# A change to a kernel

A Trainium2 kernel in Tile for eight cores. Each change is traced through the code before it is run; then its result is given, and at the end why.

## The inputs

From the reference program:

~~~python
kernel_name = 'mk_vit_tower_d1_tok_img768_r4_e8acd8'
~~~

The reference program's inputs, by name, type and shape, before any split over the cores:

~~~text
x: bfloat16 [64, 3, 224, 224]
L0_tok_freq_weight_h: bfloat16 [16]
L0_tok_freq_weight_w: bfloat16 [9]
L0_tok_proj_w: bfloat16 [192, 432]
L0_tok_proj_b: bfloat16 [192]
L0_tok_cls_token: bfloat16 [1, 1, 192]
L0_tok_position_embeddings: bfloat16 [1, 197, 192]
L0_attn_A_re: bfloat16 [192, 64]
L0_attn_A_im: bfloat16 [192, 64]
L0_attn_B_mat: bfloat16 [192, 64]
L0_attn_C_mat: bfloat16 [192, 64]
L0_attn_delta: bfloat16 [192]
L0_ffn_router_w: bfloat16 [192, 8]
L0_ffn_w_gate: bfloat16 [8, 192, 192]
L0_ffn_w_up: bfloat16 [8, 192, 192]
L0_ffn_w_down: bfloat16 [8, 192, 192]
L0_ffn_ws_gate: bfloat16 [192, 768]
L0_ffn_ws_up: bfloat16 [192, 768]
L0_ffn_ws_down: bfloat16 [768, 192]
L0_ffn_sg_w: bfloat16 [192, 1]
L0_ffn_sg_b: bfloat16 [1]
~~~

## The kernel

This version passes the check below. Parts that the changes do not touch are left out, as marked.

~~~python
import math
import ml_dtypes
import numpy as np
from concourse import bass, mybir
from concourse.libnrt import PhysicalAddress, get_dma_mask_from_physical, logical_to_physical_core_id
BF = mybir.dt.bfloat16
F32 = mybir.dt.float32
I32 = mybir.dt.int32
U32 = mybir.dt.uint32
A = mybir.AluOpType
ACTF = mybir.ActivationFunctionType
CORES = ("core_a", "core_b", "hbm")
GROUPS = [list(range(8))]
NB = 8
NP = 99
D = 192
# ... lines 17 to 27 left out
def _consts():
# ... lines 29 to 37 left out
    fw = np.concatenate([co, -si], axis=2) * valid[:, :, None, None]
    fw_ = fw.reshape(NP, -1)
    w = np.full((2, NP), 2.0 / n)
    w[0, 0] = w[1, NP - 1] = 1.0 / n
    ic = np.concatenate([co * w, -si * w], axis=2) * valid[:, :, None, None]
    c["fwic"] = _bf(np.concatenate([fw_, ic.transpose(3, 2, 1, 0).reshape(NP, -1)], axis=1))
# ... lines 44 to 51 left out
    kh, kw = np.arange(16)[:, None, None, None], np.arange(9)[None, :, None, None]
    ph, pw = np.arange(16)[None, None, :, None], np.arange(16)[None, None, None, :]
    g = np.cos(2 * np.pi * ((kh * ph + kw * pw) % 16) / 16) / 16
# ... lines 55 to 68 left out
    phs = np.concatenate(
        [
            np.broadcast_to(-0.25 * im, (128, 32)),
            np.broadcast_to(0.25 * im, (128, 7)),
            np.broadcast_to(0.25 + 0.25 * im, (128, 7)),
# ... lines 74 to 78 left out
    c["lp"] = np.ascontiguousarray(
        np.concatenate(
            [np.broadcast_to(lv, (128, 48)), phs, np.broadcast_to(np.arange(8.0), (128, 8))], axis=1
# ... lines 82 to 84 left out
def kernel(tc, ins, outs):
    nc = tc.nc
    ins = {k: v[tuple(slice(None) for _ in v.shape)] for k, v in ins.items()}
    out = outs[0]
    V, S, T, Pq = nc.vector, nc.scalar, nc.tensor, nc.gpsimd
    con = {k: nc.inline_tensor(v, name=f"c_{k}") for k, v in _consts().items()}
    from contextlib import ExitStack
    with ExitStack() as es:
        cp = es.enter_context(tc.sbuf_pool(name="cp", bufs=1))
        wk = es.enter_context(tc.sbuf_pool(name="wk", bufs=2))
        pa = es.enter_context(tc.psum_pool(name="pa", bufs=2))
        psa = es.enter_context(tc.psum_pool(name="psa", bufs=4))
        psy = es.enter_context(tc.psum_pool(name="psy", bufs=1))
        early = ExitStack()
        ep = early.enter_context(tc.sbuf_pool(name="ep", bufs=1))
        x = ins["x"]
        nat = ep.tile([24, 4, 2, 64], BF, name="nat")
        xh = ep.tile([112, 3, 3584], BF, name="xh")
        cb = cp.tile([128, 344], BF, name="cb")
        dlt = ep.tile([128, 24], BF, name="dlt")
        lp = cp.tile([128, 104], F32, name="lp")
        def ld(eng, o, i):
            eng.dma_start(out=o, in_=i)
        def ldnat(eng, i):
            src = ins[("L0_attn_A_re", "L0_attn_A_im", "L0_attn_B_mat", "L0_attn_C_mat")[i]]
            ld(eng, nat[:, i], src.unsqueeze(1).broadcast_to([24, 2, 64]))
        ld(nc.sync, lp[:], con["lp"][:, :])
# ... lines 112 to 115 left out
        ld(nc.sync, cb[:], con["cb"][:, :])
        ld(nc.scalar, dlt[:], ins["L0_attn_delta"][:].partition_broadcast(128))
        for c in range(3):
            ld(nc.sync, xh[:, c, :], x[:, c].rearrange("b (n p) w -> b n (p w)", n=14))
        idn = cb[:, 0:128]
        sel = cb[0:16, 128:344].rearrange("p (a b) -> p a b", a=3)
        io8 = lp[0:NP, 96:104]
# ... lines 123 to 126 left out
        ld(nc.gpsimd, pwn[:], ins["L0_tok_proj_w"].rearrange("(k p) f -> p k f", k=2))
        ld(nc.gpsimd, fwh[:, 0:1], ins["L0_tok_freq_weight_h"].unsqueeze(1))
        ld(nc.gpsimd, fwh[0:9, 1:2], ins["L0_tok_freq_weight_w"].unsqueeze(1))
        ld(nc.gpsimd, gm[:], con["g"][:, :].rearrange("p (a b) -> p a b", a=2))
        posb = cp.tile([NP, 2, D], F32, name="posb")
        posn = ep.tile([NP, 2, D], BF, name="posn")
        clsn = ep.tile([1, D], BF, name="clsn")
        pbb = ep.tile([NP, D], BF, name="pbb")
        pe = ins["L0_tok_position_embeddings"]
        V.memset(posn[:], 0.0)
        ld(nc.gpsimd, posn[0:98], pe[0, 0:196, :].rearrange("(p c) e -> p c e", c=2))
        ld(nc.gpsimd, posn[98:99, 0, :], pe[0, 196:197, :])
        ld(nc.gpsimd, clsn[:], ins["L0_tok_cls_token"][0])
        ld(nc.gpsimd, pbb[:], ins["L0_tok_proj_b"][:].partition_broadcast(NP))
        kd = ep.tile([64, 7, 4, NP], BF, name="kd")
        ld(nc.scalar, kd[:], con["kd"][:, :].rearrange("p (a b c) -> p a b c", a=7, b=4))
        fwic = cp.tile([NP, 2, 792], BF, name="fwic")
        ld(nc.sync, fwic[:], con["fwic"][:, :].rearrange("p (a b) -> p a b", a=2))
        fw = fwic[:, 0].rearrange("p (a b c) -> p a b c", a=2, b=4)
        ic = fwic[:, 1].rearrange("p (a b c) -> p a b c", a=4, b=2)
        rw = cp.tile([96, 2, 9], BF, name="rw")
        sgb = cp.tile([NP, 1], BF, name="sgb")
        ld(nc.scalar, rw[:, :, 0:8], ins["L0_ffn_router_w"].rearrange("(k p) e -> p k e", k=2))
        ld(nc.scalar, rw[:, :, 8:9], ins["L0_ffn_sg_w"].rearrange("(k p) e -> p k e", k=2))
        ld(nc.scalar, sgb[:], ins["L0_ffn_sg_b"][:].partition_broadcast(NP))
        wsg = cp.tile([96, 2, 768], BF, name="wsg")
        wsu = cp.tile([96, 2, 768], BF, name="wsu")
        wsd = cp.tile([128, 6, D], BF, name="wsd")
        weg = cp.tile([96, 2, 8, D], BF, name="weg")
        weu = cp.tile([96, 2, 8, D], BF, name="weu")
        wed = cp.tile([128, 12, D], BF, name="wed")
        ld(nc.sync, wsg[:], ins["L0_ffn_ws_gate"].rearrange("(k p) h -> p k h", k=2))
        ld(nc.sync, wsu[:], ins["L0_ffn_ws_up"].rearrange("(k p) h -> p k h", k=2))
        ld(nc.sync, wsd[:], ins["L0_ffn_ws_down"].rearrange("(m p) d -> p m d", p=128))
        every = cp.tile([NP, 8, 4, 24], BF, name="every")
        mine = ep.tile([NP, 4, 24], BF, name="mine")
        def tt(o, a, b, op, eng=V):
            eng.tensor_tensor(out=o, in0=a, in1=b, op=op)
        xt = cp.tile([128, 6, NB, 198], BF, name="xt")
        V.memset(xt[:, :, :, 0:1], 0.0)
        V.memset(xt[:, :, :, 197:198], 0.0)
        def reorder(c, eng):
            xr_ = ep.tile([112, 14, 256], BF, name="xr_", bufs=3)
            eng.tensor_copy(
                xr_[:].rearrange("p nw (ph pw) -> p nw ph pw", ph=16),
                xh[:, c, :].rearrange("p (ph nw pw) -> p nw ph pw", ph=16, nw=14),
            )
            return xr_
        def patch(c, xr_, engs):
            for n in range(4):
                hh, wh = n // 2, n % 2
                tps = psa.tile([128, 7, 112], BF, name="ps")
                for nw in range(7):
                    T.transpose(tps[:, nw, :], xr_[:, 7 * wh + nw, 128 * hh : 128 * hh + 128], idn[0:112, 0:112])
                dst = xt[:, 2 * c + hh, :, 1:197].rearrange("p b (h w) -> p b h w", w=14)[:, :, :, 7 * wh : 7 * wh + 7]
                sv = tps[:].rearrange("p w (b h) -> p b h w", b=8)
                if engs[n] is S:
                    S.copy(dst, sv)
                else:
                    engs[n].tensor_copy(dst, sv)
        with tc.manual_schedule():
            tp = psa.tile([128, 4, 24], BF, name="ps")
            for i in range(4):
                T.transpose(tp[:, i, :], nat[:, i].rearrange("p a b -> p (a b)"), idn[0:24, 0:24])
            pr = ep.tile([128, 4, 24], F32, name="pr")
            V.tensor_copy(pr[:], tp[:])
            dl = ep.tile([128, 24], F32, name="dl")
            V.tensor_copy(dl[:], dlt[:])
            sm = ep.tile([128, 16, 24], F32, name="sm")
            are, aim, bm, cm = (pr[:, i, :] for i in range(4))
            dr, di = sm[:, 0], sm[:, 1]
            tt(dr, dl[:], are, A.mult)
            V.scalar_tensor_tensor(out=di, in0=dl[:], scalar=1.0 / (2 * math.pi), in1=aim, op0=A.mult, op1=A.mult)
            th = ep.tile([128, 24, 48], F32, name="th")
            t2 = ep.tile([128, 24, 48], F32, name="t2")
            sn = th
            ex = ep.tile([128, 24, 39], F32, name="ex")
            MAGIC = 12582912.0
            ND = 16
            def angles(eng, d0, d1):
                n = d1 - d0
                o, o2 = th[:, d0:d1], t2[:, d0:d1]
                tt(o, di[:, d0:d1].unsqueeze(2).broadcast_to([128, n, 48]), lp[:, 0:48].unsqueeze(1).broadcast_to([128, n, 48]), A.mult, eng)
                tt(o, o, lp[:, 48:96].unsqueeze(1).broadcast_to([128, n, 48]), A.add, eng)
                eng.tensor_scalar(out=o2, in0=o, scalar1=MAGIC, scalar2=MAGIC, op0=A.add, op1=A.subtract)
                tt(o, o, o2, A.subtract, eng)
            tt(ex[:], dr.unsqueeze(2).broadcast_to([128, 24, 39]), lp[:, 0:39].unsqueeze(1).broadcast_to([128, 24, 39]), A.mult)
            S.activation(out=ex[:], in_=ex[:], func=ACTF.Exp)
            warm = ep.tile([128, 1], F32, name="warm")
            S.activation(out=warm[:], in_=lp[:, 0:1], func=ACTF.Silu)
            angles(Pq, ND, 24)
            angles(V, 0, ND)
            S.activation(out=sn[:], in_=th[:], func=ACTF.Sin, scale=6.283185)
            fps = psa.tile([72, 4], F32, name="ps")
            T.matmul(fps[:, 0:1], lhsT=sel[:, 0, :], rhs=fwh[:, 0:1], start=True, stop=True)
            T.matmul(fps[:, 1:2], lhsT=sel[:, 1, :], rhs=fwh[:, 0:1], start=True, stop=True)
            T.matmul(fps[:, 2:3], lhsT=sel[:, 2, :], rhs=fwh[:, 1:2], start=True, stop=True)
            pc = ep.tile([72, 3, 2, D], BF, name="pc")
            pps = []
            for hh in range(2):
                pp = psa.tile([72, 3, D], BF, name="ps")
                for c in range(3):
                    for e in range(2):
                        T.transpose(
                            pp[:, c, 96 * e : 96 * e + 96],
                            pwn[:, e, c * 144 + hh * 72 : c * 144 + hh * 72 + 72],
                            idn[0:96, 0:96],
                        )
                pps.append(pp)
            for hh in range(2):
                S.copy(pc[:, :, hh, :], pps[hh][:])
            hot = psy.tile([128, 344], F32, name="y0")
            for _ in range(20):
                T.matmul(hot[:], lhsT=idn, rhs=cb[:], start=True, stop=True)
            q, q2, w1, w2 = sm[:, 4], sm[:, 5], sm[:, 10], sm[:, 11]
            fs = ep.tile([72, 4], F32, name="fs")
            gh = ep.tile([72, 2, 2, 256], BF, name="gh")
            V.tensor_copy(fs[:, 0:3], fps[:, 0:3])
            tt(q, are, are, A.mult)
            V.tensor_scalar(out=fs[:, 0:2], in0=fs[:, 0:2], scalar1=fs[:, 2:3], scalar2=None, op0=A.mult)
            tt(q2, aim, aim, A.mult)
            for hh in range(2):
                V.tensor_scalar(out=gm[:, hh], in0=gm[:, hh], scalar1=fs[:, hh : hh + 1], scalar2=None, op0=A.mult)
            tt(q, q, q2, A.add)
            V.tensor_copy(gh[:, 0], gm[:])
            V.reciprocal(q, q)
            tt(gh[:, 1], gm[:], gh[:, 0], A.subtract)
            tt(q2, bm, cm, A.mult)
            xr0 = reorder(0, V)
            xr1 = reorder(1, Pq)
            tt(q, q, q2, A.mult)
            we = cp.tile([128, 6, D], BF, name="we")
            for kc in range(6):
                wp = psa.tile([128, D], F32, name="ps")
                for n, (hh, s_) in enumerate(((0, 0), (0, 1), (1, 0), (1, 1))):
                    T.matmul(
                        wp[:],
                        lhsT=gh[:, s_, hh, 128 * (kc % 2) : 128 * (kc % 2) + 128],
                        rhs=pc[:, kc // 2, hh, :],
                        start=(n == 0),
# ... lines 267 to 272 stand in the diff
            ar, ai, cr, ci, u1, u2 = (sm[:, i] for i in (2, 3, 6, 7, 8, 9))
            tt(ar, ex[:, :, 1], sn[:, :, 46], A.mult)
            tt(ai, ex[:, :, 1], sn[:, :, 47], A.mult)
            tt(xx[:], ex[:, :, 32:39], sn[:, :, 32:39], A.mult)
            V.tensor_scalar(out=ar, in0=ar, scalar1=-1.0, scalar2=None, op0=A.add)
            tt(u2, ai, aim, A.mult)
            tt(w1, ai, are, A.mult)
            tt(yy[:], ex[:, :, 32:39], sn[:, :, 39:46], A.mult)
            tt(u1, ar, are, A.mult)
            tt(w2, ar, aim, A.mult)
            tt(e2[:, 0:12], ex[:, 0:12, 0:32], sn[:, 0:12, 0:32], A.mult)
            tt(u1, u1, u2, A.add)
            tt(w1, w1, w2, A.subtract)
            tt(e2[:, 12:24], ex[:, 12:24, 0:32], sn[:, 12:24, 0:32], A.mult)
            tt(cr, u1, q, A.mult)
            tt(ci, w1, q, A.mult)
            tt(xx[:], xx[:], cr.unsqueeze(2).broadcast_to([128, 24, 7]), A.mult)
# ... lines 290 to 300 stand in the diff
                gz(j)
# ... lines 302 to 308 stand in the diff
                    T.matmul(kf[:, q_, :], lhsT=kd[:, l1, q_, :], rhs=ks[:, :, l1], start=(l1 == 0), stop=(l1 == 6))
            V.tensor_copy(mine[:], kf[:])
            with tc.collective(replica_groups=GROUPS, shared_outs=[every[:]], sems=1) as cc:
                (recv,) = cc.sems
# ... lines 313 to 540 stand in the diff
~~~

## The check

Each version is built for the chip and then run in the instruction-level simulator with its race detector on. The run must end, and the outputs must be finite and agree with the reference within bounds. A version can fail by a data race, a semaphore race, a deadlock, NaN or inf, wrong values, a read of memory that it has not written, or a refusal by the build. The simulator fills memory that was never written with NaN and refuses most reads of bytes that still belong to an earlier tile. Tile gives a tile its slot at its first write; tiles of one tag take their slots in the order in which the code first writes them, while other ready work may be reordered; a deadlock over slots is found when the kernel is built. The race detector takes semaphore waits and drains, with what follows from them, as order. Queue order serves between TensorE's matmuls and transposes, except in the row-tile case below; on another engine it does not order a compute instruction's write after an earlier compute instruction's read, whatever the distance. It also counts as data races, when nothing orders them, two engines on one PSUM bank and 32-partition quadrant, reads included; two matmuls from different row tiles of one tiling mode into one bank and quadrant; and two Pool instructions in which different Q7 cores both read or both write the same 16 partitions, the cores being counted from each operand's start partition. A wait on an engine's compute instruction covers its earlier compute instructions. Most reads of SBUF or PSUM bytes last written under another tensor's name are refused, padding included.

## Change 1, to the kernel above

~~~diff
--- before.py
+++ after.py
@@ -267,6 +267,7 @@
                         stop=(n == 3),
                     )
                 S.copy(we[:, kc, :], wp[:])
+            patch(0, xr0, (S, S, S, S))
             e2 = ep.tile([128, 24, 32], F32, name="e2")
             xx = ep.tile([128, 24, 7], F32, name="xx")
             yy = ep.tile([128, 24, 7], F32, name="yy")
@@ -290,11 +291,13 @@
             tt(yy[:], yy[:], ci.unsqueeze(2).broadcast_to([128, 24, 7]), A.mult)
             tt(xx[:], xx[:], yy[:], A.add)
             xr2 = reorder(2, V)
-            patch(0, xr0, (S, S, S, S))
+            patch(1, xr1, (S, V, S, V))
             kp = psa.tile([32, 24, 7], F32, name="ps")
             for d in range(24):
                 T.matmul(kp[:, d, :], lhsT=e2[:, d, :], rhs=xx[:, d, :], start=True, stop=True)
             G = [cp.tile([NP, 8, 768], BF, name=f"G{j}") for j in range(4)]
+            mhalf = cp.tile([NP, 4], F32, name="mhalf")
+            Pq.memset(mhalf[:], -0.5)
             def gz(j):
                 Pq.memset(G[j][:].rearrange("p a b -> p (a b)").bitcast(U32), 0)
             for j in range(3):
@@ -302,7 +305,9 @@
             ks = ep.tile([64, 24, 7], BF, name="ks")
             V.tensor_copy(ks[0:32], kp[:])
             tt(ks[32:64], kp[:], ks[0:32], A.subtract)
-            patch(1, xr1, (S, V, S, V))
+            patch(2, xr2, (V, S, V, S))
+            tt(posb[:], posn[:], pbb[:].unsqueeze(1).broadcast_to([NP, 2, D]), A.add)
+            tt(posb[0:1, 0, :], posn[0:1, 0, :], clsn[:], A.add)
             kf = psa.tile([NP, 4, 24], F32, name="ps")
             for q_ in range(4):
                 for l1 in range(7):
@@ -313,228 +318,278 @@
                 cc.remote_dma_broadcast_einops(every[:], mine[:], remote_sem=recv, repeat="R p q f -> S p R q f")
                 cc.wait_inc(recv, 16, acquire=[every[:]])
             gz(3)
-            patch(2, xr2, (V, S, V, S))
-            for k in range(2):
-                ld(nc.scalar, weg[:, k], ins["L0_ffn_w_gate"][:, 96 * k : 96 * k + 96, :].rearrange("e p h -> p e h"))
-                ld(nc.scalar, weu[:, k], ins["L0_ffn_w_up"][:, 96 * k : 96 * k + 96, :].rearrange("e p h -> p e h"))
-            ld(nc.scalar, wed[:], ins["L0_ffn_w_down"].rearrange("e h d -> (e h) d").rearrange("(m p) d -> p m d", p=128))
-            tt(posb[:], posn[:], pbb[:].unsqueeze(1).broadcast_to([NP, 2, D]), A.add)
-            tt(posb[0:1, 0, :], posn[0:1, 0, :], clsn[:], A.add)
-        kk = cp.tile([NP, 4, D], BF, name="kk")
-        V.tensor_copy(
-            kk[:].rearrange("p q (r f) -> p q r f", r=8), every[:].rearrange("p r q f -> p q r f")
-        )
-        h = cp.tile([NP, 2, NB, D], F32, name="h")
-        u = cp.tile([NP, 2, NB, D], BF, name="u")
-        mhalf = cp.tile([NP, 4], F32, name="mhalf")
-        Pq.memset(mhalf[:], -0.5)
-        def rstd(mv, need_nb, dve):
-            v = wk.tile([NP, 4], F32, name="nv")
-            (V if dve else Pq).tensor_scalar(out=v[:], in0=mv[:, :, 1], scalar1=1e-5, scalar2=None, op0=A.add)
-            y = wk.tile([NP, 4], F32, name="ny")
-            if dve:
-                yi = y[:].bitcast(I32)
-                V.tensor_scalar(out=yi, in0=v[:].bitcast(I32), scalar1=1, scalar2=None, op0=A.logical_shift_right)
-                V.tensor_scalar(out=yi, in0=yi, scalar1=-1, scalar2=1597463007, op0=A.mult, op1=A.add)
-                a = wk.tile([NP, 4], F32, name="na")
-                for _ in range(3):
-                    tt(a[:], y[:], y[:], A.mult)
-                    V.scalar_tensor_tensor(out=a[:], in0=a[:], scalar=-0.5, in1=v[:], op0=A.mult, op1=A.mult)
-                    V.scalar_tensor_tensor(out=y[:], in0=a[:], scalar=1.5, in1=y[:], op0=A.add, op1=A.mult)
-            else:
+            kk = cp.tile([NP, 4, D], BF, name="kk")
+            Pq.tensor_copy(kk[:].rearrange("p q (r f) -> p q r f", r=8), every[:].rearrange("p r q f -> p q r f"))
+            early.close()
+            lpool = es.enter_context(tc.sbuf_pool(name="late", bufs=1, reuse_waits="tile"))
+            h = cp.tile([NP, 2, NB, D], F32, name="h")
+            u = cp.tile([NP, 2, NB, D], BF, name="u")
+            gd = nc.dram_tensor("gd", [4, 8, 396], BF)
+            wgf, wuf = weg[:].rearrange("p k e h -> p k (e h)"), weu[:].rearrange("p k e h -> p k (e h)")
+            st_ = [{} for _ in range(4)]
+            def stats(j, mv, c, bb):
+                st = wk.tile([NP, 6], F32, name="st", bufs=4)
+                V.bn_stats(st[:], h[:, c, 2 * j + bb, :])
+                V.bn_aggr(mv[:, 2 * c + bb, :], st[:])
+            def rstd(mv):
+                v = wk.tile([NP, 4], F32, name="nv")
+                y = wk.tile([NP, 4], F32, name="ny")
+                nb = wk.tile([NP, 4], F32, name="nb")
+                Pq.tensor_scalar(out=v[:], in0=mv[:, :, 1], scalar1=1e-5, scalar2=None, op0=A.add)
                 tt(y[:], v[:], mhalf[:], A.pow, Pq)
-            if not need_nb:
-                return y, None
-            nb = wk.tile([NP, 4], F32, name="nb")
-            tt(nb[:], mv[:, :, 0], y[:], A.mult, Pq)
-            Pq.tensor_scalar(out=nb[:], in0=nb[:], scalar1=-1.0, scalar2=None, op0=A.mult)
-            return y, nb
-        def norm(j, dst, nact):
-            mv = wk.tile([NP, 4, 2], F32, name="mv")
-            for i in range(4):
-                c, bb = i // 2, 2 * j + i % 2
-                st = wk.tile([NP, 6], F32, name="st")
-                V.bn_stats(st[:], h[:, c, bb, :])
-                V.bn_aggr(mv[:, i, :], st[:])
-            y, nb = rstd(mv, nact > 0, j == 0)
-            for i in range(4):
-                c, bb = i // 2, 2 * j + i % 2
-                if i < nact:
+                tt(nb[:], mv[:, :, 0], y[:], A.mult, Pq)
+                Pq.tensor_scalar(out=nb[:], in0=nb[:], scalar1=-1.0, scalar2=None, op0=A.mult)
+                return y, nb
+            def apply(j, ln, dst, i, eng):
+                c, bb = i // 2, i % 2
+                mv, (y, nb) = ln
+                if eng is S:
                     S.activation(
-                        out=dst(c, i % 2), in_=h[:, c, bb, :], func=ACTF.Identity, scale=y[:, i : i + 1], bias=nb[:, i : i + 1]
+                        out=dst, in_=h[:, c, 2 * j + bb, :], func=ACTF.Identity, scale=y[:, i : i + 1], bias=nb[:, i : i + 1]
                     )
                 else:
-                    V.tensor_scalar(
-                        out=dst(c, i % 2), in0=h[:, c, bb, :], scalar1=mv[:, i, 0:1], scalar2=y[:, i : i + 1], op0=A.subtract, op1=A.mult
+                    eng.tensor_scalar(
+                        out=dst, in0=h[:, c, 2 * j + bb, :], scalar1=y[:, i : i + 1], scalar2=nb[:, i : i + 1], op0=A.mult, op1=A.add
                     )
-        def tok(j):
-            for b in (2 * j, 2 * j + 1):
-                hp = psa.tile([NP, 2, D], F32, name="ps")
-                for c in range(2):
-                    for kc in range(6):
-                        T.matmul(
-                            hp[:, c, :],
-                            lhsT=xt[:, kc, b, :].rearrange("p (l c) -> p c l", c=2)[:, c, :],
-                            rhs=we[:, kc, :],
-                            start=(kc == 0),
-                            stop=(kc == 5),
-                        )
-                tt(h[:, :, b, :], hp[:], posb[:], A.add)
-            norm(j, lambda c, bb: u[:, c, 2 * j + bb, :], 4 if j else 0)
-        def conv(j):
-            uf = lpool.tile([NP, 4, 2, D], BF, name="uf", bufs=2)
-            for q_ in range(4):
-                up = pa.tile([NP, 2, D], F32, name="pa")
-                for c in range(2):
-                    T.matmul(up[:], lhsT=fw[:, c, q_, :], rhs=u[:, c, 2 * j : 2 * j + 2, :], start=(c == 0), stop=(c == 1))
-                S.copy(uf[:, q_], up[:])
-            yf = lpool.tile([NP, 4, 2, D], BF, name="yf", bufs=2)
-            tm = lpool.tile([NP, 4, 2, D], BF, name="tm", bufs=2)
-            def kb(i):
-                return kk[:, i, :].unsqueeze(1).broadcast_to([NP, 2, D])
-            for f in range(2):
-                tt(yf[:, f], uf[:, f], kb(f), A.mult)
-                tt(tm[:, f], uf[:, 2 + f], kb(2 + f), A.mult)
-                tt(yf[:, f], yf[:, f], tm[:, f], A.subtract, V if f == 0 or j == 0 else Pq)
-                tt(yf[:, 2 + f], uf[:, f], kb(2 + f), A.mult)
-                tt(tm[:, 2 + f], uf[:, 2 + f], kb(f), A.mult)
-                tt(yf[:, 2 + f], yf[:, 2 + f], tm[:, 2 + f], A.add, V if f == 0 or j == 0 else Pq)
-            for c in range(2):
-                yp = pa.tile([NP, 2, D], F32, name="pa")
-                for q_ in range(4):
-                    T.matmul(yp[:], lhsT=ic[:, q_, c, :], rhs=yf[:, q_], start=(q_ == 0), stop=(q_ == 3))
-                tt(h[:, c, 2 * j : 2 * j + 2, :], h[:, c, 2 * j : 2 * j + 2, :], yp[:], A.add)
-        gd = nc.dram_tensor("gd", [4, 8, 396], BF)
-        gbs, xns, als = {}, {}, {}
-        def route(j):
-            xn = lpool.tile([NP, 4, D], BF, name="xn", bufs=2)
-            norm(j, lambda c, bb: xn[:, 2 * bb + c, :], 2 if j else 0)
-            xp = pa.tile([96, 2, 4, 100], BF, name="pa")
-            for t in range(4):
-                for k in range(2):
-                    T.transpose(xp[:, k, t, 0:NP], xn[:, t, 96 * k : 96 * k + 96], idn[0:NP, 0:NP])
-            xnt = lpool.tile([96, 2, 4, NP], BF, name="xnt", bufs=4)
-            V.tensor_copy(xnt[:], xp[:, :, :, 0:NP])
-            lg = pa.tile([NP, 4, 9], F32, name="pa")
-            for t in range(4):
-                for k in range(2):
-                    T.matmul(lg[:, t, :], lhsT=xnt[:, k, t, :], rhs=rw[:, k, :], start=(k == 0), stop=(k == 1))
-            L = wk.tile([NP, 4, 9], F32, name="L")
-            V.tensor_copy(L[:], lg[:])
-            m8 = wk.tile([NP, 4, 8], F32, name="m8")
-            i8 = wk.tile([NP, 4, 8], U32, name="i8")
-            for t in range(4):
-                V.max(m8[:, t, :], L[:, t, 0:8])
-                V.max_index(i8[:, t, :], m8[:, t, :], L[:, t, 0:8])
-            fi = wk.tile([NP, 4, 2], F32, name="fi")
-            V.tensor_copy(fi[:], i8[:, :, 0:2])
-            th2 = wk.tile([NP, 4, 2], F32, name="th2")
-            tt(th2[:, :, 0], m8[:, :, 0], m8[:, :, 1], A.subtract)
-            tt(th2[:, :, 1], L[:, :, 8], sgb[:].broadcast_to([NP, 4]), A.add)
-            S.activation(out=th2[:], in_=th2[:], func=ACTF.Tanh, scale=0.5)
-            al = wk.tile([NP, 4, 4], F32, name="al", bufs=4)
-            Pq.tensor_scalar(out=al[:, :, 0], in0=th2[:, :, 1], scalar1=0.5, scalar2=0.5, op0=A.mult, op1=A.add)
-            Pq.tensor_scalar(out=al[:, :, 1], in0=th2[:, :, 1], scalar1=-0.25, scalar2=0.25, op0=A.mult, op1=A.add)
-            tt(al[:, :, 2], th2[:, :, 0], al[:, :, 1], A.mult, Pq)
-            tt(al[:, :, 3], al[:, :, 1], al[:, :, 2], A.subtract, Pq)
-            tt(al[:, :, 2], al[:, :, 1], al[:, :, 2], A.add, Pq)
-            g9 = wk.tile([NP, 4, 8], BF, name="g9")
-            oh = wk.tile([NP, 2, 4, 8], F32, name="oh")
-            iob = io8.unsqueeze(1).broadcast_to([NP, 4, 8])
-            for s in range(2):
-                tt(oh[:, s], iob, fi[:, :, s : s + 1].broadcast_to([NP, 4, 8]), A.is_equal)
-                tt(oh[:, s], oh[:, s], al[:, :, 2 + s : 3 + s].broadcast_to([NP, 4, 8]), A.mult, Pq)
-            tt(g9[:], oh[:, 0], oh[:, 1], A.add, Pq)
-            gp = pa.tile([8, 4, 100], BF, name="pa")
-            for t in range(4):
-                T.transpose(gp[:, t, 0:NP], g9[:, t, :], idn[0:NP, 0:NP])
-            gt = wk.tile([8, 396], BF, name="gt")
-            V.tensor_copy(gt[:].rearrange("p (a b) -> p a b", a=4), gp[:, :, 0:NP])
-            nc.sync.dma_start(out=gd[j], in_=gt[:])
-            gb = lpool.tile([128, 12, 396], BF, name="gb", bufs=2)
-            def grow(e0, n, step):
-                return bass.AP(tensor=gd, offset=(j * 8 + e0) * 396, ap=[[0, 128], [step * 396, n], [1, 396]])
-            trip = gb[:, 0:12].rearrange("p (a b) c -> p a b c", b=3)
-            nc.sync.dma_start(out=trip[:, :, 0], in_=grow(0, 4, 2))
-            nc.sync.dma_start(out=trip[:, :, 2], in_=grow(1, 4, 2))
-            nc.sync.dma_start(out=trip[0:64, :, 1], in_=bass.AP(tensor=gd, offset=(j * 8) * 396, ap=[[0, 64], [2 * 396, 4], [1, 396]]))
-            nc.sync.dma_start(out=trip[64:128, :, 1], in_=bass.AP(tensor=gd, offset=(j * 8 + 1) * 396, ap=[[0, 64], [2 * 396, 4], [1, 396]]))
-            gbs[j], xns[j], als[j] = gb, xnt, al
-        wgf, wuf = weg[:].rearrange("p k e h -> p k (e h)"), weu[:].rearrange("p k e h -> p k (e h)")
-        def ffn(j):
-            gb, xnt, al = gbs[j], xns[j], als[j]
-            xr = xnt[:].rearrange("p k t l -> p k (t l)")
-            for ph, chunks in enumerate(
-                ([(wsg[:], wsu[:], wsd, m) for m in range(6)], [(wgf, wuf, wed, m) for m in range(12)])
-            ):
-                yp = [psy.tile([NP, 2, D], F32, name=f"y{b}") for b in range(2)]
-                for n, (wg, wu, wd, m) in enumerate(chunks):
-                    gp_, up_ = psa.tile([128, 396], F32, name="ps"), psa.tile([128, 396], F32, name="ps")
-                    for dst, w in ((gp_, wg), (up_, wu)):
+            def stage_a(j, pool, tag):
+                d = st_[j]
+                def tok(bb):
+                    b = 2 * j + bb
+                    if bb == 0:
+                        d["mv"] = wk.tile([NP, 4, 2], F32, name="mv")
+                    hp = pool.tile([NP, 2, D], F32, name=tag)
+                    for c in range(2):
+                        for kc in range(6):
+                            T.matmul(
+                                hp[:, c, :],
+                                lhsT=xt[:, kc, b, :].rearrange("p (l c) -> p c l", c=2)[:, c, :],
+                                rhs=we[:, kc, :],
+                                start=(kc == 0),
+                                stop=(kc == 5),
+                            )
+                    tt(h[:, :, b, :], hp[:], posb[:], A.add)
+                    for c in range(2):
+                        stats(j, d["mv"], c, bb)
+                def ln1():
+                    d["ln"] = (d["mv"], rstd(d["mv"]))
+                def unorm():
+                    for i in range(4):
+                        apply(j, d["ln"], u[:, i // 2, 2 * j + i % 2, :], i, S if i % 2 == 0 or j >= 2 else V)
+                def dft(f):
+                    if f == 0:
+                        d["uf"] = lpool.tile([NP, 4, 2, D], BF, name="uf", bufs=2)
+                        d["yf"] = lpool.tile([NP, 4, 2, D], BF, name="yf", bufs=2)
+                        d["tm"] = lpool.tile([NP, 4, 2, D], BF, name="tm", bufs=2)
+                    for q_ in (f, 2 + f):
+                        up = pool.tile([NP, 2, D], F32, name=tag)
+                        for c in range(2):
+                            T.matmul(up[:], lhsT=fw[:, c, q_, :], rhs=u[:, c, 2 * j : 2 * j + 2, :], start=(c == 0), stop=(c == 1))
+                        S.copy(d["uf"][:, q_], up[:])
+                def cmul(f):
+                    uf, yf, tm = d["uf"], d["yf"], d["tm"]
+                    def kb(i):
+                        return kk[:, i, :].unsqueeze(1).broadcast_to([NP, 2, D])
+                    e = V if j < 2 else Pq
+                    tt(yf[:, f], uf[:, f], kb(f), A.mult)
+                    tt(tm[:, f], uf[:, 2 + f], kb(2 + f), A.mult)
+                    tt(yf[:, 2 + f], uf[:, f], kb(2 + f), A.mult)
+                    tt(tm[:, 2 + f], uf[:, 2 + f], kb(f), A.mult)
+                    tt(yf[:, f], yf[:, f], tm[:, f], A.subtract, e)
+                    tt(yf[:, 2 + f], yf[:, 2 + f], tm[:, 2 + f], A.add, e)
+                def inv(c):
+                    if c == 0:
+                        d["mv"] = wk.tile([NP, 4, 2], F32, name="mv")
+                    yp = pool.tile([NP, 2, D], F32, name=tag)
+                    for q_ in range(4):
+                        T.matmul(yp[:], lhsT=ic[:, q_, c, :], rhs=d["yf"][:, q_], start=(q_ == 0), stop=(q_ == 3))
+                    hs = h[:, c, 2 * j : 2 * j + 2, :]
+                    tt(hs, hs, yp[:], A.add)
+                    for bb in range(2):
+                        stats(j, d["mv"], c, bb)
+                def ln2():
+                    d["ln"] = (d["mv"], rstd(d["mv"]))
+                def xnorm():
+                    d["xn"] = lpool.tile([NP, 4, D], BF, name="xn", bufs=2)
+                    for i in range(4):
+                        apply(j, d["ln"], d["xn"][:, 2 * (i % 2) + i // 2, :], i, S if i < 2 else V)
+                def xtr():
+                    xp = pa.tile([96, 2, 4, 100], BF, name="pa")
+                    for t in range(4):
                         for k in range(2):
-                            T.matmul(dst[:], lhsT=w[:, k, 128 * m : 128 * m + 128], rhs=xr[:, k, :], start=(k == 0), stop=(k == 1))
-                    sg = lpool.tile([128, 396], BF, name="sg", bufs=3)
-                    S.activation(out=sg[:], in_=gp_[:], func=ACTF.Silu)
-                    hd = lpool.tile([128, 396], BF, name="hd", bufs=4)
-                    tt(hd[:], up_[:], sg[:], A.mult)
-                    if ph == 1:
-                        hg = lpool.tile([128, 396], BF, name="hg", bufs=4)
-                        tt(hg[:], hd[:], gb[:, m, :], A.mult, Pq if m % 3 != 2 else V)
-                        hd = hg
+                            T.transpose(xp[:, k, t, 0:NP], d["xn"][:, t, 96 * k : 96 * k + 96], idn[0:NP, 0:NP])
+                    d["xnt"] = lpool.tile([96, 2, 4, NP], BF, name="xnt", bufs=4)
+                    S.copy(d["xnt"][:], xp[:, :, :, 0:NP])
+                def router():
+                    xnt = d["xnt"]
+                    lg = pa.tile([NP, 4, 9], F32, name="pa")
                     for t in range(4):
-                        T.matmul(
-                            yp[t // 2][:, t % 2, :],
-                            lhsT=hd[:, 99 * t : 99 * t + 99],
-                            rhs=wd[:, m, :],
-                            start=(n == 0 and t % 2 == 0),
-                            stop=(n == len(chunks) - 1),
-                            skip_group_check=True,
-                        )
-                if ph == 0:
+                        for k in range(2):
+                            T.matmul(lg[:, t, :], lhsT=xnt[:, k, t, :], rhs=rw[:, k, :], start=(k == 0), stop=(k == 1))
+                    L = wk.tile([NP, 4, 9], F32, name="L")
+                    V.tensor_copy(L[:], lg[:])
+                    m8 = wk.tile([NP, 4, 8], F32, name="m8")
+                    i8 = d["i8"] = wk.tile([NP, 4, 8], U32, name="i8")
+                    for t in range(4):
+                        V.max(m8[:, t, :], L[:, t, 0:8])
+                    th2 = d["th2"] = wk.tile([NP, 4, 2], F32, name="th2")
+                    tt(th2[:, :, 0], m8[:, :, 0], m8[:, :, 1], A.subtract)
+                    tt(th2[:, :, 1], L[:, :, 8], sgb[:].broadcast_to([NP, 4]), A.add)
+                    S.activation(out=th2[:], in_=th2[:], func=ACTF.Tanh, scale=0.5)
+                    for t in range(4):
+                        V.max_index(i8[:, t, :], m8[:, t, :], L[:, t, 0:8])
+                def gates():
+                    th2 = d["th2"]
+                    fi = wk.tile([NP, 4, 2], F32, name="fi")
+                    V.tensor_copy(fi[:], d["i8"][:, :, 0:2])
+                    oh = wk.tile([NP, 2, 4, 8], F32, name="oh")
+                    for s_ in range(2):
+                        tt(oh[:, s_], io8.unsqueeze(1).broadcast_to([NP, 4, 8]), fi[:, :, s_ : s_ + 1].broadcast_to([NP, 4, 8]), A.is_equal)
+                    al = d["al"] = lpool.tile([NP, 4, 4], F32, name="al", bufs=4)
+                    Pq.tensor_scalar(out=al[:, :, 1], in0=th2[:, :, 1], scalar1=-0.25, scalar2=0.25, op0=A.mult, op1=A.add)
+                    Pq.tensor_scalar(out=al[:, :, 0], in0=th2[:, :, 1], scalar1=0.5, scalar2=0.5, op0=A.mult, op1=A.add)
+                    tt(al[:, :, 2], th2[:, :, 0], al[:, :, 1], A.mult, Pq)
+                    tt(al[:, :, 3], al[:, :, 1], al[:, :, 2], A.subtract, Pq)
+                    tt(al[:, :, 2], al[:, :, 1], al[:, :, 2], A.add, Pq)
+                    for s_ in range(2):
+                        tt(oh[:, s_], oh[:, s_], al[:, :, 2 + s_ : 3 + s_].broadcast_to([NP, 4, 8]), A.mult, Pq)
+                    g9 = d["g9"] = wk.tile([NP, 4, 8], BF, name="g9")
+                    tt(g9[:], oh[:, 0], oh[:, 1], A.add, Pq)
+                def gsend():
+                    gp = pa.tile([8, 4, 100], BF, name="pa")
+                    for t in range(4):
+                        T.transpose(gp[:, t, 0:NP], d["g9"][:, t, :], idn[0:NP, 0:NP])
+                    gt = wk.tile([8, 396], BF, name="gt")
+                    S.copy(gt[:].rearrange("p (a b) -> p a b", a=4), gp[:, :, 0:NP])
+                    nc.sync.dma_start(out=gd[j], in_=gt[:])
+                def gload():
+                    gb = d["gb"] = lpool.tile([128, 12, 396], BF, name="gb", bufs=2)
+                    def grow(e0, n, np_=128):
+                        return bass.AP(tensor=gd, offset=(j * 8 + e0) * 396, ap=[[0, np_], [2 * 396, n], [1, 396]])
+                    trip = gb[:].rearrange("p (a b) c -> p a b c", b=3)
+                    nc.sync.dma_start(out=trip[:, :, 0], in_=grow(0, 4))
+                    nc.sync.dma_start(out=trip[0:64, :, 1], in_=grow(0, 4, 64))
+                    nc.sync.dma_start(out=trip[64:128, :, 1], in_=grow(1, 4, 64))
+                    nc.sync.dma_start(out=trip[:, :, 2], in_=grow(1, 4))
+                return [
+                    lambda: tok(0), lambda: tok(1), ln1, unorm, lambda: dft(0),
+                    lambda: (dft(1), cmul(0)), lambda: cmul(1), lambda: inv(0), lambda: inv(1),
+                    ln2, xnorm, xtr, router, gates, gsend, gload,
+                ]
+            LAG = 3
+            CH = [(wsg[:], wsu[:], wsd, m, 0) for m in range(6)] + [(wgf, wuf, wed, m, 1) for m in range(12)]
+            pend = []
+            hold = [0]
+            yt = {}
+            outs_ = {}
+            def up_part(j, n):
+                wg, wu, wd, m, ph = CH[n]
+                d = st_[j]
+                xr = d["xnt"][:].rearrange("p k t l -> p k (t l)")
+                gp_, up_ = psa.tile([128, 396], F32, name="ps"), psa.tile([128, 396], F32, name="ps")
+                for dst, w in ((gp_, wg), (up_, wu)):
+                    for k in range(2):
+                        T.matmul(dst[:], lhsT=w[:, k, 128 * m : 128 * m + 128], rhs=xr[:, k, :], start=(k == 0), stop=(k == 1))
+                sg = lpool.tile([128, 396], BF, name="sg", bufs=3)
+                S.activation(out=sg[:], in_=gp_[:], func=ACTF.Silu)
+                hd = lpool.tile([128, 396], BF, name="hd", bufs=6)
+                tt(hd[:], up_[:], sg[:], A.mult)
+                if ph == 1:
+                    hg = lpool.tile([128, 396], BF, name="hg", bufs=6)
+                    tt(hg[:], hd[:], d["gb"][:, m, :], A.mult, Pq if m % 3 != 2 else V)
+                    hd = hg
+                pend.append((j, n, hd))
+            def down_part():
+                j, n, hd = pend.pop(0)
+                wg, wu, wd, m, ph = CH[n]
+                first, last = n in (0, 6), n in (5, 17)
+                if first:
+                    yt[0] = [psy.tile([NP, 2, D], F32, name=f"y{b}") for b in range(2)]
+                yp = yt[0]
+                for t in range(4):
+                    T.matmul(
+                        yp[t // 2][:, t % 2, :],
+                        lhsT=hd[:, 99 * t : 99 * t + 99],
+                        rhs=wd[:, m, :],
+                        start=(first and t % 2 == 0),
+                        stop=last,
+                        skip_group_check=True,
+                    )
+                if n == 5:
                     for t in range(4):
                         hs = h[:, t % 2, 2 * j + t // 2, :]
                         V.scalar_tensor_tensor(
-                            out=hs, in0=yp[t // 2][:, t % 2, :], scalar=al[:, t, 0:1], in1=hs, op0=A.mult, op1=A.add
+                            out=hs, in0=yp[t // 2][:, t % 2, :], scalar=st_[j]["al"][:, t, 0:1], in1=hs, op0=A.mult, op1=A.add
                         )
-            o = lpool.tile([NP, 2, 2, D], BF, name="o", bufs=4)
-            for b in range(2):
-                tt(o[:, b], yp[b][:], h[:, :, 2 * j + b, :], A.add)
-            return o
-        def send(cc, j, o):
-            of = o[:].rearrange("p b c e -> p (b c e)")
-            for arm in tc.SwitchCoreId([mybir.EngineType.Pool], n=128):
-                rank = arm.logical % 8
-                root = arm.logical - rank
-                if rank == 0:
-                    if j == 0:
-                        cc.wait_entry_barrier(synchronizes=[g[:] for g in G])
-                    n = 0
-                    for r in range(1, 8):
-                        m = get_dma_mask_from_physical(logical_to_physical_core_id(root + r), int(arm))
-                        n += bin(m).count("1")
-                    cc.wait_inc(cc.sems[j], n, acquire=[G[j][:]])
-                else:
-                    dst = logical_to_physical_core_id(root)
-                    pa = PhysicalAddress.from_phys(dst)
-                    m = get_dma_mask_from_physical(int(arm), dst)
-                    cc.remote_dma(G[j][:, rank], of, remote_sem=cc.sems[j], pid=pa.pnc, routing_id=pa.rid, dma_engine_mask=m)
-            for b in range(2):
-                bb = 2 * j + b
-                eng = nc.sync if b == 0 else nc.scalar
-                ov = out[:, :, :].rearrange("(r b) l e -> b r l e", b=NB)[bb]
-                eng.dma_start(out=ov[0, 0:196].rearrange("(p c) e -> p (c e)", c=2), in_=o[0:98, b].rearrange("p c e -> p (c e)"))
-                eng.dma_start(out=ov[0, 196:197], in_=o[98:99, b, 0])
-                eng.dma_start(
-                    out=ov[1:8, 0:196].rearrange("r (p c) e -> p r (c e)", c=2), in_=G[j][0:98, 1:8, 384 * b : 384 * b + 384]
-                )
-                eng.dma_start(out=ov[1:8, 196:197].rearrange("r l e -> l r e"), in_=G[j][98:99, 1:8, 384 * b : 384 * b + 192])
-        early.close()
-        lpool = es.enter_context(tc.sbuf_pool(name="late", bufs=1, reuse_waits="tile"))
-        with tc.collective(replica_groups=GROUPS, shared_outs=[g[:] for g in G], sems=4) as cc:
-            for j in range(4):
-                tok(j)
-                conv(j)
-                route(j)
-            for j in range(4):
-                o = ffn(j)
-                send(cc, j, o)
+                if n == 17:
+                    o = outs_[j] = lpool.tile([NP, 2, 2, D], BF, name="o", bufs=4)
+                    for b in range(2):
+                        tt(o[:, b], yp[b][:], h[:, :, 2 * j + b, :], A.add)
+                return last
+            def drain(limit):
+                if hold[0]:
+                    hold[0] -= 1
+                    return
+                n = 0
+                while len(pend) > limit and n < 2:
+                    n += 1
+                    if down_part():
+                        hold[0] = 1
+                        return
+            def send(cc, j):
+                o = outs_[j]
+                of = o[:].rearrange("p b c e -> p (b c e)")
+                for arm in tc.SwitchCoreId([mybir.EngineType.Pool], n=128):
+                    rank = arm.logical % 8
+                    root = arm.logical - rank
+                    if rank == 0:
+                        if j == 0:
+                            cc.wait_entry_barrier(synchronizes=[g[:] for g in G])
+                        n = 0
+                        for r in range(1, 8):
+                            m = get_dma_mask_from_physical(logical_to_physical_core_id(root + r), int(arm))
+                            n += bin(m).count("1")
+                        cc.wait_inc(cc.sems[j], n, acquire=[G[j][:]])
+                    else:
+                        dst = logical_to_physical_core_id(root)
+                        pad = PhysicalAddress.from_phys(dst)
+                        m = get_dma_mask_from_physical(int(arm), dst)
+                        cc.remote_dma(G[j][:, rank], of, remote_sem=cc.sems[j], pid=pad.pnc, routing_id=pad.rid, dma_engine_mask=m)
+                for b in range(2):
+                    bb = 2 * j + b
+                    ov = out[:, :, :].rearrange("(r b) l e -> b r l e", b=NB)[bb]
+                    eng = nc.sync
+                    eng.dma_start(out=ov[0, 0:196].rearrange("(p c) e -> p (c e)", c=2), in_=o[0:98, b].rearrange("p c e -> p (c e)"))
+                    eng.dma_start(out=ov[0, 196:197], in_=o[98:99, b, 0])
+                    eng.dma_start(
+                        out=ov[1:8, 0:196].rearrange("r (p c) e -> p r (c e)", c=2), in_=G[j][0:98, 1:8, 384 * b : 384 * b + 384]
+                    )
+                    eng.dma_start(out=ov[1:8, 196:197].rearrange("r l e -> l r e"), in_=G[j][98:99, 1:8, 384 * b : 384 * b + 192])
+            with tc.collective(replica_groups=GROUPS, shared_outs=[g[:] for g in G], sems=4) as cc:
+                a0, a1 = stage_a(0, psa, "ps"), stage_a(1, psa, "ps")
+                nxt = {0: stage_a(2, pa, "pa"), 1: stage_a(3, pa, "pa")}
+                for k in range(len(a0)):
+                    a0[k]()
+                    if k == 4:
+                        for kh in range(2):
+                            ld(nc.scalar, weg[:, kh], ins["L0_ffn_w_gate"][:, 96 * kh : 96 * kh + 96, :].rearrange("e p h -> p e h"))
+                            ld(nc.scalar, weu[:, kh], ins["L0_ffn_w_up"][:, 96 * kh : 96 * kh + 96, :].rearrange("e p h -> p e h"))
+                        ld(nc.scalar, wed[:], ins["L0_ffn_w_down"].rearrange("e h d -> (e h) d").rearrange("(m p) d -> p m d", p=128))
+                    if k >= 1 and k <= 11:
+                        a1[k - 1]()
+                rest = a1[11:]
+                for j in range(4):
+                    steps = nxt.get(j, [])
+                    for n in range(18):
+                        up_part(j, n)
+                        if j == 0 and n < len(rest):
+                            rest[n]()
+                        elif n >= (len(rest) if j == 0 else 1) and steps:
+                            steps.pop(0)()
+                        drain(LAG)
+                        if j > 0 and n == 6:
+                            send(cc, j - 1)
+                    while steps:
+                        steps.pop(0)()
+                while pend:
+                    drain(0)
+                send(cc, 3)
~~~

### Trace

1. The hunks in order.
- `patch(0, xr0, …)` moves before `e2`/`xx`/`yy`, `patch(1, …)` before `kp`, and `patch(2, …)` before `kf`; these touch `psa` tag "ps" (4 banks) and `xt`. The `posb` adds move up, as does `mhalf`.
- After `gz(3)`, `kk` goes from V to Pool. `early.close()`, the late pool and the final collective now sit inside `manual_schedule`.
- `norm`/`tok`/`conv`/`route` become 16 step closures per j. Two of the four j use `psa`; the other two use `pa`.
- `rstd` is always on Pool; `st` gets 4 bufs; `al` moves to the late pool; `hd`/`hg` get 6 bufs.
- `ffn` becomes `up_part`/`down_part` with `pend` and `LAG = 3`. `send` trails by one j, and its stores all go on sync.

2. Moved patches. `xr0`, `xr1` and `xr2` come from `reorder` before each use, and `xr_` has bufs=3. Each `tps` is transposed and then copied before the next tile. Could `kp` be held too long? It is filled after `patch(1)` and read by `ks` before `patch(2)`, so its readers precede any tile that reuses its bank. `posb` reads `posn`, `pbb` and `clsn`, loaded well above and before `early.close()`.

3. Early pool closing. Is an early tile read after the close? Later code uses `xt`, `we`, `posb`, `fw`, `ic`, `rw`, `sgb`, `lp`, `cb`, `kk`, the `ws`/`we` weight tiles, `G` and `mhalf`. Those whose allocation is printed come from `cp`. `mine` is read only in the first collective, closed by then. The reused bytes carry `reuse_waits="tile"`.

4. Space. The late pool per partition: `uf`, `yf`, `tm` 3·2·3072 = 18432; `xn` 3072; `xnt` 6336; `gb` 19008; `sg` 2376; `hd` and `hg` 9504; `o` 6144; `al` 256. That is about 65 KB, while the early pool holds `xh` 21504, `xr_` 21504, `th`, `t2`, `kd` and more. The growth is small. Banks: pa 2 + psa 4 + y0 + y1 = 8, as before.

5. Layer-norm arithmetic. `mv[:, 2 * c + bb, :]` matches `i // 2`, `i % 2`. `nb = -mean·y`, and both forms give h·y + nb. The destination `2 * (i % 2) + i // 2` equals the old `2 * bb + c`. `y` and `nb` are both F32, so the two pointer scalars share a dtype, as the Trainium skill's scalar-operand page requires. `mhalf` is set before the first `rstd`.

6. Complex multiply. `dft(0)` fills q 0 and 2; `dft(1)` fills 1 and 3 before `cmul(0)`/`cmul(1)`. `yf[f]` and `yf[2+f]` cover all four before `inv`. The Pool forms touch SBUF only, start at partition 0, and replace nothing that reads PSUM. The reads of `xp` and `gp` moved to S, which may read PSUM.

7. Step loop. k=0 runs a0[0]; k=1 runs a0[1], a1[0]; k=11 runs a0[11], a1[10]; k=15 runs a0[15]. So `rest` is a1[11..15], five steps. `mv` order: 0, 1, 0 at k=7, 1 at k=8; the first is last read in `ln1` at k=2, so two slots suffice. `ny`/`nb` of stage 0 are last read at k=3 and refilled at k=9. `weg`, `weu` and `wed` load at k=4, before n=6.

8. FFN j=0. n=0..4 run `rest`, giving stage 1 its `xnt`, `al` and `gb`. n=5..17 run 13 steps of stage 2, through `router`; `gates`, `gsend` and `gload` follow the loop. So `gb` of stage 2 takes stage 0's slot after `up_part(0, 17)`, the last reader.

9. FFN j=1. Steps run from n=1, so all 16 are gone at n=16, and `gload` of stage 3 comes at n=16. With bufs=2 it takes stage 1's slot, yet `up_part(1, 17)` still reads `d["gb"][:, 11, :]`. Is that a deadlock? The blocked instruction is a sync DMA. The remaining reader is the V multiply (m=11, 11 % 3 = 2), which needs `hd` from PE, S and V and the already loaded `gb` of stage 1. None of these waits on the sync queue. The next sync entries are stage 3's other loads and, at j=2 n=6, the stores of `send(1)`. So sync stalls until V reads and then goes on: a wait without a cycle, provided that the order is held per engine and not across engines. Each engine has its own stream, and nothing printed shows a cross-engine order.

10. `pend`. The steady state is append to 4, pop to 3. After a last piece, `hold` skips one drain: 4 pending, then 5, then two pops to 3. Before any append at most 4 are pending (n-4..n-1), so n-6 is released from the 6 `hd`/`hg` slots.
The first down part at n=0 or 6 writes new y tiles, after the readers at n=5 or 17 were issued. `al` for j=2 exists by the tail of j=0. The final `while pend: drain(0)` loses a held trip and then empties.

11. `send(cc, 0)` at j=1, n=6. `down_part(0, 17)` pops by about n=2 or 3, so `outs_[0]` exists. On rank 0 Pool waits for the other cores' writes into `G[0]`. Those cores need the entry barrier too; rank 0's own wait for it stands at the same `j == 0` point, before its `cc.wait_inc`. Rank 0's own sync stores wait for this acquire, and stage 3's `gsend` queues behind them, but no other core waits on those. `pad` replaces the local `pa`; the pool name stays intact either way.

12. DRAM `gd`. `gd[j]` is written on sync and read by `gload` one step later, with the same tensor handle and offsets as before. The skill says two DMAs on one queue are unordered, so a wait is needed; Tile derives it from the access to `gd`. Different j use disjoint rows.

13. PSUM sharing. In `yp` two t share a bank: start only at t even, disjoint columns, so the clear comes first. `skip_group_check` stays. Live tiles keep separate banks, and readers are tracked per bank.

14. Weighing. No wrong index, missing writer or unordered access follows from the printed lines. The riskiest new access is stage 3's `gload` at n=16, issued ahead of stage 1's last gate read; the V multiply of `up_part(1, 17)` does not depend on sync and so releases the slot. A build that ordered all engines strictly together would call that a slot deadlock, the main remaining risk. The forecast is a pass.

Verdict before the run: it passes the check (chance of passing: 69 in 100).

### Result

The version passed the check.

## Why change 1 passed

A near version read memory that it had not written, or went out of bounds:

~~~text
concourse.bass_interp.WorkerFailure: Worker process crashed during simulation: 1 (exit code 1), 2 (exit code 1), 3 (exit code 1), 4 (exit code 1), 5 (exit code 1), 6 (exit code 1), 7 (exit code 1)
Worker 1 raised RuntimeError: Attempt to read data for sbuf tensor u_507 (id: 56) accessed memory that's uninitialized
(The other workers' errors are in this exception's `raised`, and on stderr.)
~~~

From that version to this one:

~~~diff
--- before.py
+++ after.py
@@ -571,7 +571,7 @@
                     a0[k]()
                     if k == 4:
-                        for k in range(2):
-                            ld(nc.scalar, weg[:, k], ins["L0_ffn_w_gate"][:, 96 * k : 96 * k + 96, :].rearrange("e p h -> p e h"))
-                            ld(nc.scalar, weu[:, k], ins["L0_ffn_w_up"][:, 96 * k : 96 * k + 96, :].rearrange("e p h -> p e h"))
+                        for kh in range(2):
+                            ld(nc.scalar, weg[:, kh], ins["L0_ffn_w_gate"][:, 96 * kh : 96 * kh + 96, :].rearrange("e p h -> p e h"))
+                            ld(nc.scalar, weu[:, kh], ins["L0_ffn_w_up"][:, 96 * kh : 96 * kh + 96, :].rearrange("e p h -> p e h"))
                         ld(nc.scalar, wed[:], ins["L0_ffn_w_down"].rearrange("e h d -> (e h) d").rearrange("(m p) d -> p m d", p=128))
                     if k >= 1 and k <= 11:
~~~

It passes because every stage step runs once and in order. The easiest place to break was the interleave under `for k in range(len(a0)):`. The inner load loop sits between `a0[k]()` and `a1[k - 1]()`, and its variable is `kh`, so `k` is still 4 afterwards and `a1[3]`, the `unorm` of stage 1, runs.

In the near version the inner loop is `for k in range(2):`. Python leaves `k` at 1, so `if k >= 1 and k <= 11:` calls `a1[0]`, `tok(0)`, a second time, and `unorm` of stage 1 is skipped. The outer loop resumes at 5 and `a1[4]`, `dft(0)`, reads `u[:, c, 2 * j : 2 * j + 2, :]` with j=1, batches 2 and 3, which only that `unorm` writes. The message names `u_507` as uninitialized. It does not name the reading instruction; the `dft(0)` matmul is likely.

The deciding rule is Python's loop scoping, read from the code; the refusal comes from the message.

On a chip. No chip run of this version is shown, and a pass in the simulator leaves that open.

The trace in hindsight. Step 7 decided the loop, but it ran k=0, 1, 11 and 15 and never checked that `k` survives the loads at 4, where `kh` matters; step 14 put the risk on `gload`.

Step 10 is false in "loses a held trip and then empties": `hold` is 0 on entry; the first `drain(0)` pops two of three, the second pops the last and only then sets it.

Step 11 is false in "On rank 0 Pool waits": `cc.wait_inc` by default only declares the count; the stores reading `G[0]` wait.

Step 9 rested on a guess about the builder's slot order, step 12 on Tile tracking `gd`; the pass settles both for this build.

To carry over. When a block containing a loop is moved into another Python loop, check that its variable does not overwrite the outer index used afterwards, and run the trip that enters the block by hand.
